# Rescheduling of the layer-1 attention step loop: placement of key, value, shift and maxima jobs, and PE interleaving of score matmuls with maxima matmuls

A Trainium2 kernel in raw Bass, reviewed for correctness before it was run.

## The reference

~~~python
import numpy as np
import jax
import jax.numpy as jnp
def _softmax(x, axis=-1):
    return jax.nn.softmax(x, axis=axis)
def _gelu(x):
    return jax.nn.gelu(x, approximate=True)
def _silu(x):
    return jax.nn.silu(x)
def _sigmoid(x):
    return jax.nn.sigmoid(x)
def _layernorm(x, axis=-1, eps=1e-05):
    m = jnp.mean(x, axis=axis, keepdims=True)
    v = jnp.var(x, axis=axis, keepdims=True)
    return (x - m) / jnp.sqrt(v + eps)
def _scatter_add(tgt, idx, src, axis=0):
    return tgt.at[idx].add(src)
def _segment_sum(src, seg, n):
    return jax.ops.segment_sum(src, seg, n)
kernel_name = 'mk_xattn_ffn_d2_seqx_r8_58f21c'
def setup_inputs(seed: int=0):
    np.random.seed(seed)
    _w = jnp.asarray
    def _rec_inputs():
        import jax
        import jax.numpy as jnp
        _rk = jax.random.key(seed)
        x = -0.0003929 + 0.9999 * jax.random.normal(jax.random.fold_in(_rk, 1), (4, 256, 256), jnp.float32)
        _lenS = 256 - jax.random.randint(jax.random.fold_in(_rk, 7), (4,), 0, max(1, 256 // 4) + 1, jnp.int32)
        _lenS2 = 1601 - jax.random.randint(jax.random.fold_in(_rk, 8), (4,), 0, max(1, 1601 // 4) + 1, jnp.int32)
        _ctx_2048P = jax.random.normal(jax.random.fold_in(_rk, 11), (4, 16, 256), jnp.float32)
        _ctx_2048c = jax.random.dirichlet(jax.random.fold_in(_rk, 511), 0.3 * jnp.ones((16,), jnp.float32), (4, 1601))
        _ctx_2048t = jnp.einsum('bsk,bkd->bsd', _ctx_2048c, _ctx_2048P)
        _ctx_2048t = _ctx_2048t * jax.lax.rsqrt(jnp.mean(jnp.square(_ctx_2048t)) + 1e-12) * 0.953939
        ctx_2048 = -1.39393e-06 + 0.999914 * (_ctx_2048t + 0.3 * jax.random.normal(jax.random.fold_in(_rk, 611), (4, 1601, 256), jnp.float32))
        itok_BxS_0_1023 = jax.random.randint(jax.random.fold_in(_rk, 12), (4, 256), 0, 128, jnp.int32)
        return (x, ctx_2048, itok_BxS_0_1023)
    x, ctx_2048, itok_BxS_0_1023 = _rec_inputs()
    def _L0_xattn_setup():
        import jax, jax.numpy as jnp
        import numpy as np
        B, Lq, Lk = (2, 512, 128)
        Q_DIM, KV_DIM = (256, 256)
        H, HD = (16, 128)
        KVC, QC, R = (64, 96, 64)
        LOOKBACK = 8
        NEG = -1e+30
        def _rope(x, L):
            half = x.shape[-1] // 2
            inv_freq = 1.0 / 10000.0 ** (jnp.arange(half, dtype=jnp.float32) / half)
            ang = jnp.arange(L, dtype=jnp.float32)[:, None] * inv_freq
            cos, sin = (jnp.cos(ang), jnp.sin(ang))
            x1, x2 = (x[..., :half], x[..., half:])
            return jnp.concatenate([x1 * cos - x2 * sin, x1 * sin + x2 * cos], axis=-1)
        key = jax.random.key(seed)
        ks = jax.random.split(key, 11)
        def w(k, shape, fan_in):
            return jax.random.normal(k, shape, jnp.float32) / np.sqrt(fan_in).astype(np.float32)
        return {'q': jax.random.normal(ks[0], (B, Lq, Q_DIM), jnp.float32), 'kv': jax.random.normal(ks[1], (B, Lk, KV_DIM), jnp.float32), 'seg_id': jnp.sort(jax.random.randint(ks[2], (B, Lq), 0, Lk), axis=-1), 'W_kvc': w(ks[3], (KV_DIM, KVC), KV_DIM), 'W_dq': w(ks[4], (Q_DIM, QC), Q_DIM), 'W_uq': w(ks[5], (QC, H * HD), QC), 'W_qr': w(ks[6], (QC, H * R), QC), 'W_uk': w(ks[7], (KVC, H * HD), KVC), 'W_kr': w(ks[8], (KVC, R), KVC), 'W_uv': w(ks[9], (KVC, H * HD), KVC), 'W_o': w(ks[10], (H * HD, Q_DIM), H * HD)}
    _L0_xattn_all = _L0_xattn_setup()
    _L0_xattn_in = {k: v for k, v in _L0_xattn_all.items() if k in ('W_kvc', 'W_dq', 'W_uq', 'W_qr', 'W_uk', 'W_kr', 'W_uv', 'W_o')}
    del _L0_xattn_all
    def _L0_ffn_setup():
        import jax, jax.numpy as jnp
        import numpy as np
        B, S, D, I, E, K = (4, 128, 256, 128, 8, 2)
        key = jax.random.key(seed)
        ks = jax.random.split(key, 7)
        def w(k, shape, fan_in):
            return jax.random.normal(k, shape, dtype=jnp.float32) * fan_in ** (-0.5)
        return {'hidden_states': jax.random.normal(ks[0], (B, S, D), dtype=jnp.float32), 'router_w': w(ks[1], (D, E), D), 'gate_up_w': w(ks[2], (E, D, 2 * I), D), 'down_w': w(ks[3], (E, I, D), I), 'shared_gate_w': w(ks[4], (D, I), D), 'shared_up_w': w(ks[5], (D, I), D), 'shared_down_w': w(ks[6], (I, D), I)}
    _L0_ffn_all = _L0_ffn_setup()
    _L0_ffn_in = {k: v for k, v in _L0_ffn_all.items() if k in ('router_w', 'gate_up_w', 'down_w', 'shared_gate_w', 'shared_up_w', 'shared_down_w')}
    del _L0_ffn_all
    def _L1_xattn_setup():
        import jax, jax.numpy as jnp
        import numpy as np
        NUM_HEADS = 16
        def _qdq(x):
            s = jnp.maximum(jnp.max(jnp.abs(x), axis=-1, keepdims=True) / 127.0, 1e-08)
            return jnp.clip(jnp.round(x / s), -127.0, 127.0) * s
        key = jax.random.key(seed)
        ks = jax.random.split(key, 8)
        B, N, M, D = (2, 512, 64, 256)
        w_std = 0.02
        return {'x': jax.random.normal(ks[0], (B, N, D), jnp.float32), 'cond': jax.random.normal(ks[1], (B, M, D), jnp.float32), 'wq': jax.random.normal(ks[2], (D, D), jnp.float32) * w_std, 'bq': jax.random.normal(ks[3], (D,), jnp.float32) * w_std, 'wkv': jax.random.normal(ks[4], (2 * D, D), jnp.float32) * w_std, 'bkv': jax.random.normal(ks[5], (2 * D,), jnp.float32) * w_std, 'wp': jax.random.normal(ks[6], (D, D), jnp.float32) * w_std, 'bp': jax.random.normal(ks[7], (D,), jnp.float32) * w_std}
    _L1_xattn_all = _L1_xattn_setup()
    _L1_xattn_in = {k: v for k, v in _L1_xattn_all.items() if k in ('wq', 'bq', 'wkv', 'bkv', 'wp', 'bp')}
    del _L1_xattn_all
    def _L1_ffn_setup():
        import jax, jax.numpy as jnp
        import numpy as np
        DIM = 256
        N_EXPERTS = 8
        TOP_K = 2
        key = jax.random.key(seed)
        ks = jax.random.split(key, 5)
        x = jax.random.normal(ks[0], (4, 512, DIM), dtype=jnp.float32)
        W_up = jax.random.normal(ks[1], (DIM, DIM), dtype=jnp.float32) * (1.0 / np.sqrt(DIM))
        W_down = jax.random.normal(ks[2], (DIM, DIM), dtype=jnp.float32) * (1.0 / np.sqrt(DIM))
        W_gate = jax.random.normal(ks[3], (N_EXPERTS, DIM), dtype=jnp.float32) * (1.0 / np.sqrt(DIM))
        W_expert = jax.random.normal(ks[4], (DIM, DIM), dtype=jnp.float32) * (1.0 / np.sqrt(DIM))
        return {'x': x, 'W_up': W_up, 'W_down': W_down, 'W_gate': W_gate, 'W_expert': W_expert}
    _L1_ffn_all = _L1_ffn_setup()
    _L1_ffn_in = {k: v for k, v in _L1_ffn_all.items() if k in ('W_up', 'W_down', 'W_gate', 'W_expert')}
    del _L1_ffn_all
    return {'x': x, 'ctx_2048': ctx_2048, 'itok_BxS_0_1023': itok_BxS_0_1023, 'L0_xattn_W_kvc': _L0_xattn_in['W_kvc'], 'L0_xattn_W_dq': _L0_xattn_in['W_dq'], 'L0_xattn_W_uq': _L0_xattn_in['W_uq'], 'L0_xattn_W_qr': _L0_xattn_in['W_qr'], 'L0_xattn_W_uk': _L0_xattn_in['W_uk'], 'L0_xattn_W_kr': _L0_xattn_in['W_kr'], 'L0_xattn_W_uv': _L0_xattn_in['W_uv'], 'L0_xattn_W_o': _L0_xattn_in['W_o'], 'L0_ffn_router_w': _L0_ffn_in['router_w'], 'L0_ffn_gate_up_w': _L0_ffn_in['gate_up_w'], 'L0_ffn_down_w': _L0_ffn_in['down_w'], 'L0_ffn_shared_gate_w': _L0_ffn_in['shared_gate_w'], 'L0_ffn_shared_up_w': _L0_ffn_in['shared_up_w'], 'L0_ffn_shared_down_w': _L0_ffn_in['shared_down_w'], 'L1_xattn_wq': _L1_xattn_in['wq'], 'L1_xattn_bq': _L1_xattn_in['bq'], 'L1_xattn_wkv': _L1_xattn_in['wkv'], 'L1_xattn_bkv': _L1_xattn_in['bkv'], 'L1_xattn_wp': _L1_xattn_in['wp'], 'L1_xattn_bp': _L1_xattn_in['bp'], 'L1_ffn_W_up': _L1_ffn_in['W_up'], 'L1_ffn_W_down': _L1_ffn_in['W_down'], 'L1_ffn_W_gate': _L1_ffn_in['W_gate'], 'L1_ffn_W_expert': _L1_ffn_in['W_expert']}
def reference(x, ctx_2048, itok_BxS_0_1023, L0_xattn_W_kvc, L0_xattn_W_dq, L0_xattn_W_uq, L0_xattn_W_qr, L0_xattn_W_uk, L0_xattn_W_kr, L0_xattn_W_uv, L0_xattn_W_o, L0_ffn_router_w, L0_ffn_gate_up_w, L0_ffn_down_w, L0_ffn_shared_gate_w, L0_ffn_shared_up_w, L0_ffn_shared_down_w, L1_xattn_wq, L1_xattn_bq, L1_xattn_wkv, L1_xattn_bkv, L1_xattn_wp, L1_xattn_bp, L1_ffn_W_up, L1_ffn_W_down, L1_ffn_W_gate, L1_ffn_W_expert):
    import jax
    import jax.numpy as jnp
    def _L0_xattn_ref(q, kv, seg_id, W_kvc, W_dq, W_uq, W_qr, W_uk, W_kr, W_uv, W_o):
        import jax, jax.numpy as jnp
        import numpy as np
        B, Lq, Lk = (2, 512, 128)
        Q_DIM, KV_DIM = (256, 256)
        H, HD = (16, 128)
        KVC, QC, R = (64, 96, 64)
        LOOKBACK = 8
        NEG = -1e+30
        def _rope(x, L):
            half = x.shape[-1] // 2
            inv_freq = 1.0 / 10000.0 ** (jnp.arange(half, dtype=jnp.float32) / half)
            ang = jnp.arange(L, dtype=jnp.float32)[:, None] * inv_freq
            cos, sin = (jnp.cos(ang), jnp.sin(ang))
            x1, x2 = (x[..., :half], x[..., half:])
            return jnp.concatenate([x1 * cos - x2 * sin, x1 * sin + x2 * cos], axis=-1)
        b, lq, _ = q.shape
        lk = kv.shape[1]
        kv_c = kv @ W_kvc
        q_c = q @ W_dq
        q_nope = (q_c @ W_uq).reshape(b, lq, H, HD).transpose(0, 2, 1, 3)
        q_rope = (q_c @ W_qr).reshape(b, lq, H, R).transpose(0, 2, 1, 3)
        k_nope = (kv_c @ W_uk).reshape(b, lk, H, HD)
        v = (kv_c @ W_uv).reshape(b, lk, H, HD)
        k_rope = kv_c @ W_kr
        q_rope = _rope(q_rope, lq)
        k_rope = _rope(k_rope, lk)
        scale = 1.0 / np.sqrt(HD + R).astype(np.float32)
        scores = (jnp.einsum('bhqd,bkhd->bhqk', q_nope, k_nope) + jnp.einsum('bhqr,bkr->bhqk', q_rope, k_rope)) * scale
        k_ids = jnp.arange(lk)[None, None, :]
        qs = seg_id[:, :, None]
        good = (k_ids <= qs) & (k_ids >= qs - LOOKBACK)
        scores = jnp.where(good[:, None, :, :], scores, NEG)
        attn = jax.nn.softmax(scores, axis=-1)
        out = jnp.einsum('bhqk,bkhd->bqhd', attn, v).reshape(b, lq, H * HD)
        return out @ W_o
    def _L0_ffn_ref(hidden_states, router_w, gate_up_w, down_w, shared_gate_w, shared_up_w, shared_down_w):
        import jax, jax.numpy as jnp
        import numpy as np
        B, S, D, I, E, K = (4, 128, 256, 128, 8, 2)
        Bb, Ss, Dd = hidden_states.shape
        x = hidden_states.reshape(-1, Dd)
        T = x.shape[0]
        shared = jax.nn.silu(x @ shared_gate_w) * (x @ shared_up_w) @ shared_down_w
        logits = x @ router_w
        top_val, top_idx = jax.lax.top_k(logits, K)
        probs = jnp.zeros_like(logits).at[jnp.arange(T)[:, None], top_idx].set(jax.nn.sigmoid(top_val))
        xin = probs.T[:, :, None] * x[None]
        gu = jnp.einsum('etd,edf->etf', xin, gate_up_w)
        gate, up = jnp.split(gu, 2, axis=-1)
        h = jax.nn.silu(gate) * up
        expert_out = jnp.einsum('eti,eid->etd', h, down_w)
        combined = shared + expert_out.sum(axis=0)
        return combined.reshape(Bb, Ss, Dd)
    def _L1_xattn_ref(x, cond, wq, bq, wkv, bkv, wp, bp):
        import jax, jax.numpy as jnp
        import numpy as np
        NUM_HEADS = 16
        def _qdq(x):
            s = jnp.maximum(jnp.max(jnp.abs(x), axis=-1, keepdims=True) / 127.0, 1e-08)
            return jnp.clip(jnp.round(x / s), -127.0, 127.0) * s
        B, N, C = x.shape
        M = cond.shape[1]
        H = NUM_HEADS
        Dh = C // H
        q = _qdq(x) @ _qdq(wq).T + bq
        kv = cond @ wkv.T + bkv
        k, v = jnp.split(kv, 2, axis=-1)
        q = q.reshape(B, N, H, Dh)
        k = k.reshape(B, M, H, Dh)
        v = v.reshape(B, M, H, Dh)
        scale = 1.0 / np.sqrt(Dh)
        attn = jax.nn.softmax(jnp.einsum('bnhd,bmhd->bhnm', q, k) * scale, axis=-1)
        o = jnp.einsum('bhnm,bmhd->bnhd', attn, v).reshape(B, N, C)
        out = _qdq(o) @ _qdq(wp).T + bp
        return out
    def _L1_ffn_ref(x, W_up, W_down, W_gate, W_expert):
        import jax, jax.numpy as jnp
        import numpy as np
        DIM = 256
        N_EXPERTS = 8
        TOP_K = 2
        logits = jnp.einsum('bsd,ed->bse', x, W_gate)
        routing_weights, selected_experts = jax.lax.top_k(logits, TOP_K)
        shared_out = jnp.einsum('bsd,od->bso', jax.nn.relu(jnp.einsum('bsd,od->bso', x, W_up)), W_down)
        rw = jax.nn.softmax(routing_weights, axis=-1)
        expert_out = jnp.einsum('bsd,do->bso', x, W_expert)
        moe_out = jnp.sum(rw, axis=-1, keepdims=True) * expert_out
        return shared_out + moe_out
    x = x + _L0_xattn_ref(_layernorm(x, axis=-1), ctx_2048, itok_BxS_0_1023, L0_xattn_W_kvc, L0_xattn_W_dq, L0_xattn_W_uq, L0_xattn_W_qr, L0_xattn_W_uk, L0_xattn_W_kr, L0_xattn_W_uv, L0_xattn_W_o)
    x = x + _L0_ffn_ref(_layernorm(x, axis=-1), L0_ffn_router_w, L0_ffn_gate_up_w, L0_ffn_down_w, L0_ffn_shared_gate_w, L0_ffn_shared_up_w, L0_ffn_shared_down_w)
    x = x + _L1_xattn_ref(_layernorm(x, axis=-1), ctx_2048, L1_xattn_wq, L1_xattn_bq, L1_xattn_wkv, L1_xattn_bkv, L1_xattn_wp, L1_xattn_bp)
    x = x + _L1_ffn_ref(_layernorm(x, axis=-1), L1_ffn_W_up, L1_ffn_W_down, L1_ffn_W_gate, L1_ffn_W_expert)
    return x
_drawn_inputs = setup_inputs
def setup_inputs(seed=0):
    import zlib
    import numpy as np
    out = dict(_drawn_inputs(seed))
    spreads = {}
    factors = {'L1_xattn_wq': 40.985,
     'L1_xattn_bq': 200.0,
     'L1_xattn_bkv': 8.0,
     'L1_xattn_bp': 3.826,
     'L1_ffn_W_gate': 200.0}
    for name, (base, spread) in spreads.items():
        noise = np.random.default_rng([zlib.crc32(name.encode()), seed]).standard_normal(out[name].shape)
        drawn = base * np.exp(spread * noise) if base else spread * noise
        out[name] = jnp.asarray(drawn.astype(out[name].dtype))
    for name, factor in factors.items():
        out[name] = (out[name] * factor).astype(out[name].dtype)
    return out
~~~

## The kernel before

This version passed the check below.

Parts that the change does not touch are left out, as marked.

~~~python
from contextlib import ExitStack
import numpy as np
import concourse.bass as bass
from concourse import mybir
F32 = mybir.dt.float32
BF16 = mybir.dt.bfloat16
I32 = mybir.dt.int32
U32 = mybir.dt.uint32
ACT = mybir.ActivationFunctionType
ALU = mybir.AluOpType
AX_X = mybir.AxisListType.X
P = 128
B, LQ, D = 4, 256, 256
KEYS = 1601
TOK = B * LQ
TILES = TOK // P
FC = D // P
H = 16
HD, KVC, QC, R = 128, 64, 96, 64
LOOKBACK = 8
K0 = 128
MASK = float(2.0 ** 99)
SCALE0 = float(1.0 / np.sqrt(HD + R).astype(np.float32))
E, I = 8, 128
HB = E + 1
DH = D // H
SCALE1 = float(1.0 / np.sqrt(DH))
KT = (KEYS + P - 1) // P
KLAST = KEYS - (KT - 1) * P
HALF = H // 2
STAGES = B * 2
QUADS = STAGES * 2
STEPS = QUADS * KT
STACK_Q = (0, 0, 1, 0, 2, 1)
STACK_K = (0, 1, 0, 2, 0, 1)
SROWS = len(STACK_Q) * DH
VW = DH + 1
CH = [(0, 401), (401, 400), (801, 400), (1201, 400)]
MAGIC = float(1.5 * 2 ** 23)
LN_EPS = 1e-5
def schedule():
    beside = {}
    def put(quad, kt, job):
        beside.setdefault((quad, kt), []).append(job)
    for quad in range(QUADS + 1):
        if quad + 1 < QUADS:
            for n in range(8 * len(CH)):
                put(quad, n // 3, ("max", quad + 1, n))
            put(quad, 12, ("shift", quad + 1))
        s = quad // 2
        if quad % 2 == 0 and 2 <= s + 1 < STAGES:
            for c in range(len(CH)):
                put(quad, c, ("k", s + 1, c))
            if (s + 1) % 2 == 0:
                for j in range((KT + 1) // 2):
                    put(quad, 4 + j, ("v", (s + 1) // 2, j))
        if quad >= 1:
            put(quad, 2, ("out", quad - 1))
        if quad >= 4 and quad % 4 == 0:
            for n in range(10):
                put(quad, 3 + n, ("tail", 2 * (quad // 4 - 1) + n // 5, n % 5))
    return beside
BESIDE = schedule()
def program(nc, x_in, ctx_in, ctx0_in, seg_in, ident_in, tabs_in, kk_in, ones_in, wkvc_in, wkr_in, wkrs_in,
            wdq_in, wuq_in, wuk_in, wqr_in, wqrs_in, wuv_in, wo_in, router_in, gu_in, sgu_in, down_in, sdown_in,
            wq_in, wp_in, wkv_in, bk_in, rows_in, wup_in, wdn_in, wex_in, wg_in, out):
    with ExitStack() as ctx:
        def sb(name, cols, dt=F32):
            return ctx.enter_context(nc.sbuf_tensor(name, [P, cols], dt))
        def sem(name):
            return ctx.enter_context(nc.semaphore(name))
        ps = ctx.enter_context(nc.psum_tensor("ps", [P, 8 * 512], F32))
        def bank(i, n=1):
            return ps[:, i * 512:(i + n) * 512]
        r1 = sb("r1", 13 * TOK)
        r2 = sb("r2", H * TOK // 2)
        r3 = sb("r3", 7168)
        r4 = sb("r4", FC * KEYS)
        r5 = sb("r5", 4096)
        r6 = sb("r6", 6912)
        x = sb("x", TILES * D)[:, :].rearrange("p (t d) -> p t d", t=TILES)
        ident = sb("ident", P)
        identb = sb("identb", P, BF16)
        wkvT = sb("wkvT", FC * 2 * D)[:, :].rearrange("p (c n) -> p c n", c=FC)
        bk = sb("bk", FC)
        rows = sb("rows", 5 * D)[:, :].rearrange("p (r d) -> p r d", r=5)
        BQ, BV, BP, SWQ, SWP = (rows[:, i, :] for i in range(5))
        wintT = sb("wintT", 2 * FC * D, BF16)[:, :].rearrange("p (m c n) -> p m c n", m=2, c=FC)
        router = sb("router", FC * E)[:, :].rearrange("p (c n) -> p c n", c=FC)
        kk = sb("kk", P)
        segi = sb("segi", TILES, I32)
        small = sb("small", 512)
        def qf(h):
            return r1[:, h * TOK:(h + 1) * TOK] if h < 13 else r6[:, 3584 + (h - 13) * TOK:3584 + (h - 12) * TOK]
        wuq = r2[:, 0:1536].rearrange("p (h n) -> p h n", h=H)
        wuk = r2[:, 1536:2560].rearrange("p (h n) -> p h n", h=H)
        wuv = r2[:, 2560:3584].rearrange("p (h n) -> p h n", h=H)
        wo = r2[:, 3584:7680].rearrange("p (h n) -> p h n", h=H)
        weff = r3[0:QC, 0:2048].rearrange("p (h n) -> p h n", h=H)
        wqrs = r3[0:QC, 2048:3072].rearrange("p (h n) -> p h n", h=H // 2)
        wuvo = r3[:, 3072:5120].rearrange("p (h n) -> p h n", h=H // 2)
        pT = r3[:, 5120:7168].rearrange("p (h n) -> p h n", h=H)
        ctx0 = r3[:, 5120:6144].rearrange("p (c n) -> p c n", c=FC)
        xnT = r5[:, 0:2048].rearrange("p (c t) -> p c t", c=FC)
        qcT = r5[0:QC, 2048:3072]
        tabs = r5[:, 3072:4096].rearrange("p (k t) -> p k t", k=4)
        sm = [r5[:, i * 2048:(i + 1) * 2048].rearrange("p (h n) -> p h n", h=H) for i in range(2)]
        kf0 = [r6[:, i * 512:(i + 1) * 512] for i in range(2)]
        kvtok = r6[:, 1024:1280].rearrange("p (b n) -> p b n", b=B)
        ropet = [r6[:, 1280 + i * 512:1792 + i * 512] for i in range(2)]
        olat = r6[:, 2304:3328].rearrange("p (h n) -> p h n", h=H // 2)
        maskb = [r6[:, 3328 + 64 * i:3392 + 64 * i].bitcast(BF16) for i in range(2)]
        wkvc = r4[:, 0:256].rearrange("p (c n) -> p c n", c=FC)
        wkr = r4[0:KVC, 256:384]
        wkrs = r4[0:KVC, 384:512]
        wdq = r4[:, 512:704].rearrange("p (c n) -> p c n", c=FC)
        wnat = r4[:, 1024:2048].rearrange("p (m c n) -> p m c n", m=2, c=FC)
        wmag = r4[:, 2048:3072].rearrange("p (m c n) -> p m c n", m=2, c=FC)
        wint = r4[:, 704:960].bitcast(BF16).rearrange("p (c n) -> p c n", c=FC)
        wint2 = sb("wint2", FC * D, BF16)[:, :].rearrange("p (c n) -> p c n", c=FC)
        xn = [sb(f"xn{i}", D) for i in range(2)]
# ... lines 122 to 173 left out
        kscr = nc.dram_tensor("kscr", (2, 3, P, KEYS), BF16, kind="Internal").ap()
        qscr = nc.dram_tensor("qscr", (3, D, TOK), BF16, kind="Internal").ap()
        ld_const, ld_x, ld_key, ld_q, ld_vo, ld_w1, ld_ctx, ld_ffn, ld_ffn1, ld_ones = (
            sem(n) for n in ("ld_const", "ld_x", "ld_key", "ld_q", "ld_vo", "ld_w1", "ld_ctx", "ld_ffn", "ld_ffn1",
                             "ld_ones"))
        dve_chain, act_chain, pool_chain = sem("dve_chain"), sem("act_chain"), sem("pool_chain")
        (m_mm, m_ev, kv_mm, kv_ev, rope_mm, rope_done, kvt_mm, kvt_ev, eps_rdy, rstd_rdy, xn_rdy, xnT_mm, xnT_ev,
# ... lines 181 to 192 left out
        (k_mm, k_ev, ks_a, ks_b, ks_c, kpart_rdy, k_wr, v_mm, v_ev, vone_rdy, mx_mm, mx_rdy, nst_rdy, sh_mm,
         sh_rdy, sc_mm, ex_rdy, av_mm, po_rdy, po_zero, ot_mm, o_rdy, oi_rdy, oiT_mm, oiT_ev, wp_mm, x3_rdy, x3T_mm,
         x3T_ev, up_mm, up_rdy, dtop_rdy, etop_rdy, y_mm, y_ev, y_rdy) = (sem(n) for n in (
             "k_mm", "k_ev", "ks_a", "ks_b", "ks_c", "kpart_rdy", "k_wr", "v_mm", "v_ev", "vone_rdy",
             "mx_mm", "mx_rdy", "nst_rdy", "sh_mm", "sh_rdy", "sc_mm", "ex_rdy", "av_mm", "po_rdy", "po_zero",
             "ot_mm", "o_rdy", "oi_rdy", "oiT_mm", "oiT_ev", "wp_mm", "x3_rdy", "x3T_mm", "x3T_ev", "up_mm",
             "up_rdy", "dtop_rdy", "etop_rdy", "y_mm", "y_ev", "y_rdy"))
# ... lines 200 to 205 left out
        def _(sp):
# ... lines 207 to 222 left out
            sp.wait_ge(x1_rdy, TILES)
            load(ld_ones, (kst[SROWS:SROWS + 3], ones_in))
            load(ld_ffn, (gu, gu_in), (sgu, sgu_in), (down[:, 0:E, :], down_in), (down[:, E, :], sdown_in))
            def stack_keys(s):
# ... lines 227 to 232 left out
                if s >= 2:
                    sp.wait_ge(sc_mm, 2 * KT * (s - 1))
                for g, j in enumerate(STACK_K):
                    sp.dma_start(kst[g * DH:(g + 1) * DH, s % 2], kscr[s % 2, j].rearrange("(h d) k -> d h k", d=DH))\
                        .then_inc(k_stk[s % 2], 16)
            stack_keys(0)
            stack_keys(1)
            sp.wait_ge(k_mm, 2 * len(CH))
            sp.wait_ge(v_mm, (KT + 1) // 2)
            load(ld_ctx, (ctxT, ctx_in[1]))
# ... lines 243 to 259 left out
            def store(b):
                for t in (2 * b, 2 * b + 1):
                    sp.wait_ge(y_rdy, t + 1)
                    sp.dma_start(out[t * P:(t + 1) * P, :], y[t % 2][:, :]).then_inc(stored[t % 2], 16)
            for s in range(2, STAGES):
                stack_keys(s)
                if s % 2 == 1 and s // 2 + 1 < B:
                    sp.wait_ge(k_mm, len(CH) * (s + 1))
                    sp.wait_ge(v_mm, (KT + 1) // 2 * (s // 2 + 1))
                    load(ld_ctx, (ctxT, ctx_in[s // 2 + 1]))
# ... lines 270 to 275 left out
        def _(pool):
# ... lines 277 to 313 left out
            for t in range(TILES + 2):
# ... lines 315 to 323 left out
                if t >= 2:
                    split_queries(t - 2)
            for s in range(2, STAGES):
                split_keys(s)
                if s % 2 == 1:
# ... lines 329 to 335 left out
        def _(pe):
# ... lines 337 to 397 left out
            for hf in range(2):
                at = slice(hf * 512, (hf + 1) * 512)
                for h in range(H):
                    n = hf * H + h
                    if n >= 4:
                        pe.wait_ge(qa_ev, n - 3)
                    else:
                        pe.wait_ge(m_ev, 3 + n)
                    mm(bank(n % 4), weff[:, h, :], qcT[:, at], start=True, stop=True).then_inc(qa_mm, 1)
# ... lines 407 to 470 left out
            def keys(s, c, bnk):
                a, n = CH[c]
                for k in range(FC):
                    last = mm(bank(bnk)[:, 0:n], wkvT[:, k, (s % 2) * P:(s % 2 + 1) * P], ctxT[:, k, a:a + n],
                              start=k == 0, stop=k == FC - 1)
                last.then_inc(k_mm, 1)
            def values(b, j, bnk):
                for i in range(2 * j, min(2 * j + 2, KT)):
                    n = P if i < KT - 1 else KLAST
                    for k in range(FC):
                        last = mm(bank(bnk)[0:n, (i % 2) * D:(i % 2 + 1) * D], ctxT[:, k, i * P:i * P + n],
                                  wkvT[:, k, D:2 * D], start=k == 0, stop=k == FC - 1)
                last.then_inc(v_mm, 1)
            NV = (KT + 1) // 2
# ... lines 485 to 487 left out
            for s in range(2):
                for c in range(len(CH)):
                    if len(done) >= 2:
                        pe.wait_ge(*done[-2])
                    keys(s, c, 6 + len(done) % 2)
                    done.append((k_ev, len(CH) * s + c + 1))
            for j in range(NV):
                pe.wait_ge(*done[-2])
                values(0, j, 6 + len(done) % 2)
                done.append((v_ev, j + 1))
            def turn_h(t):
                pe.wait_ge(xn_rdy, TILES + 1 + t + max(0, t - 2))
                if t == 0:
                    pe.wait_ge(v_ev, NV)
# ... lines 502 to 504 left out
            def gate_up(t, c):
# ... lines 506 to 508 left out
                if n >= 4:
                    pe.wait_ge(hid_rdy, n - 3)
                w = gu[:, :, c * 512:(c + 1) * 512] if c < 4 else sgu
                for k in range(FC):
                    last = mm(bank(n % 4)[:, 0:w.shape[2]], hT[t % 2][:, k, :], w[:, k, :], start=k == 0,
# ... lines 514 to 538 left out
                pe.wait_ge(lg_rdy, min(t + 3, TILES))
                if t >= 1:
                    pe.wait_ge(q1T_ev, t)
                for c in range(FC):
                    last = nc.tensor.transpose(bank(7).bitcast(BF16)[:, c * P:(c + 1) * P],
                                               xq[t % 2][:, c * P:(c + 1) * P], identb[:, :])
                last.then_inc(xqT_mm, 1)
            def project_q(t):
                pe.wait_ge(xqT_ev, t + 1)
                for k in range(FC):
                    last = mm(bank(7)[:, 0:D], xqT[:, k, :], wintT[:, 0, k, :], start=k == 0, stop=k == FC - 1)
                last.then_inc(q1_mm, 1)
            def turn_q(t):
                pe.wait_ge(q1_rdy, t + 1)
                for c in range(FC):
                    last = nc.tensor.transpose(bank(7)[:, c * P:(c + 1) * P], qtok[:, c * P:(c + 1) * P], ident[:, :])
                last.then_inc(q1T_mm, 1)
            pe.wait_ge(ld_ffn, 64)
            for t in range(TILES + 2):
                if t < TILES:
                    if t >= 3:
                        pe.wait_ge(q1T_ev, t - 2)
                    turn_h(t)
                    gate_up(t, 0)
                    route(t)
                    gate_up(t, 1)
                if 1 <= t <= TILES:
                    combine(t - 1)
                if t >= 2:
                    turn_xq(t - 2)
                if t < TILES:
                    gate_up(t, 2)
                if t >= 2:
                    project_q(t - 2)
                if t < TILES:
                    gate_up(t, 3)
                if t >= 2:
                    turn_q(t - 2)
                if t < TILES:
                    gate_up(t, 4)
            taken = [(q1T_ev, TILES)]
            def bank7(reader, value):
                pe.wait_ge(*taken[0])
                taken[0] = (reader, value)
            def max_scores(quad, n):
                b, s, u, c = quad // 4, quad // 2, n // len(CH), n % len(CH)
                h = 4 * (quad % 4) + u // 2
                ca = 8 * len(CH) * quad + n
                if n == 0:
                    pe.wait_ge(k_stk[s % 2], 96 * (s // 2 + 1))
                    pe.wait_ge(q_stk[b], 96)
                if ca >= 2:
                    pe.wait_ge(mx_rdy, ca - 1)
                a, m = CH[c]
                q0 = b * LQ + (u % 2) * P
                mm(bank(ca % 2)[:, 0:m], qst[0:SROWS, h, q0:q0 + P], kst[0:SROWS, s % 2, h % HALF, a:a + m],
                   start=True, stop=True).then_inc(mx_mm, 1)
            def shift(quad):
                bank7(sh_rdy, quad + 1)
                pe.wait_ge(nst_rdy, quad + 1)
                tb = bank(7).bitcast(BF16)
                for u in range(8):
                    last = nc.tensor.transpose(tb[SROWS:SROWS + 3, u * P:(u + 1) * P], nst[quad % 2][:, u, :],
                                               identb[:, :])
                last.then_inc(sh_mm, 1)
            def scores(quad, kt):
                i, b, s = KT * quad + kt, quad // 4, quad // 2
                n = P if kt < KT - 1 else KLAST
                if kt == 0:
                    pe.wait_ge(sh_rdy, quad + 1)
                if i == 0:
                    pe.wait_ge(ld_ones, 16)
                if i >= 2:
                    pe.wait_ge(ex_rdy, i - 1)
                for k in range(4):
                    h = 4 * (quad % 4) + k
                    last = mm(bank(2 + 2 * (i % 2), 2)[0:n, k * LQ:(k + 1) * LQ],
                              kst[0:SROWS + 3, s % 2, h % HALF, kt * P:kt * P + n],
                              qst[0:SROWS + 3, h, b * LQ:(b + 1) * LQ], start=True, stop=True)
                last.then_inc(sc_mm, 1)
            def weigh(i):
                quad, kt = i // KT, i % KT
                b = quad // 4
                n = P if kt < KT - 1 else KLAST
                pe.wait_ge(ex_rdy, i + 1)
                if kt == 0:
                    pe.wait_ge(v_ev, NV * (b + 1))
                    if quad >= 1:
                        pe.wait_ge(po_rdy, quad)
                if i == 0:
                    pe.wait_ge(vone_rdy, 1)
                    pe.wait_ge(po_zero, 1)
                for k in range(4):
                    h = 4 * (quad % 4) + k
                    last = mm(bank(6)[32 * k:32 * k + VW, 0:LQ], vx[0:n, b % 2, kt, h, :],
                              pr[i % 3][0:n, k * LQ:(k + 1) * LQ], start=kt == 0, stop=kt == KT - 1,
                              skip_group_check=True)
                last.then_inc(av_mm, 1)
            def turn_out(quad):
                bank7(o_rdy, quad + 1)
                pe.wait_ge(po_rdy, quad + 1)
                for q in range(2):
                    last = nc.tensor.transpose(bank(7)[:, q * P:(q + 1) * P], poS[quad % 2][:, q * P:(q + 1) * P],
                                               ident[:, :])
                last.then_inc(ot_mm, 1)
            def tail(t, part):
                if part == 0:
                    bank7(oiT_ev, t + 1)
                    pe.wait_ge(oi_rdy, t + 1)
                    for c in range(FC):
                        last = nc.tensor.transpose(bank(7).bitcast(BF16)[:, c * P:(c + 1) * P],
                                                   xq[t % 2][:, c * P:(c + 1) * P], identb[:, :])
                    last.then_inc(oiT_mm, 1)
                if part == 1:
                    bank7(x3_rdy, t + 1)
                    pe.wait_ge(oiT_ev, t + 1)
                    for k in range(FC):
                        last = mm(bank(7)[:, 0:D], xqT[:, k, :], wintT[:, 1, k, :], start=k == 0, stop=k == FC - 1)
                    last.then_inc(wp_mm, 1)
                if part == 2:
                    bank7(x3T_ev, t + 1)
                    pe.wait_ge(x3_rdy, t + 1)
                    pe.wait_ge(xn_rdy, 3 * TILES + t + 1)
                    for c in range(FC):
                        last = nc.tensor.transpose(bank(7)[:, c * P:(c + 1) * P],
                                                   xn[t % 2][:, c * P:(c + 1) * P], ident[:, :])
                    last.then_inc(x3T_mm, 1)
                if part == 3:
                    bank7(up_rdy, t + 1)
                    pe.wait_ge(x3T_ev, t + 1)
                    if t == 0:
                        pe.wait_ge(ld_ffn1, 64)
                    for f in range(FC):
                        for k in range(FC):
                            mm(bank(7)[:, f * P:(f + 1) * P], wup[:, k, f * P:(f + 1) * P], hT[0][:, k, :],
                               start=k == 0, stop=k == FC - 1)
                    for k in range(FC):
                        last = mm(bank(7)[:, D:D + E], hT[0][:, k, :], wg[:, k, :], start=k == 0, stop=k == FC - 1)
                    last.then_inc(up_mm, 1)
                if part == 4:
                    bank7(y_ev, t + 1)
                    pe.wait_ge(up_rdy, t + 1)
                    for k in range(FC):
                        mm(bank(7)[:, 0:D], upT[:, k, :], wdn[:, k, :], start=k == 0, stop=k == FC - 1)
                    for k in range(FC):
                        last = mm(bank(7)[:, D:2 * D], hT[0][:, k, :], wex[:, k, :], start=k == 0, stop=k == FC - 1)
                    last.then_inc(y_mm, 1)
            def beside(quad, kt):
                for what, *a in BESIDE.get((quad, kt), []):
                    if what == "max":
                        max_scores(*a)
                    elif what == "shift":
                        shift(*a)
                    elif what == "k":
                        s, c = a
                        bank7(k_ev, len(CH) * s + c + 1)
                        if c == 0:
                            pe.wait_ge(ld_ctx, 16 * (s // 2 + 1))
                        keys(s, c, 7)
                    elif what == "v":
                        b, j = a
                        bank7(v_ev, NV * b + j + 1)
                        values(b, j, 7)
                    elif what == "out":
                        turn_out(*a)
                    elif what == "tail":
                        tail(*a)
            for n in range(8 * len(CH)):
                max_scores(0, n)
            shift(0)
            for quad in range(QUADS):
                for kt in range(KT):
                    scores(quad, kt)
                    if quad or kt:
                        weigh(KT * quad + kt - 1)
                    beside(quad, kt)
            weigh(STEPS - 1)
            for kt in range(KT):
                beside(QUADS, kt)
        @block.scalar
        def _(act):
            fn = nc.scalar.activation
            act.wait_ge(kv_mm, 1)
            fn(kf0[1][0:KVC, :], bank(6)[0:KVC, :], ACT.Copy).then_inc(kv_ev, 1)
            fn(kf0[0][KVC:P, :], bank(6)[KVC:P, :], ACT.Copy).then_inc(kv_ev, 1)
            act.wait_ge(kvt_mm, 1)
            fn(kvtok, bank(5)[:, 0:B * KVC].rearrange("p (b n) -> p b n", b=B), ACT.Copy).then_inc(kvt_ev, 1)
            act.wait_ge(ld_q, 96)
            for g in range(2):
                act.wait_ge(m_mm, g + 1)
                src = bank(g)[0:QC, :].rearrange("p (h n) -> p h n", h=8)
                fn(weff[:, 8 * g:8 * g + 8:2, R:P], src[:, 0::2, :], ACT.Copy)
                fn(weff[:, 8 * g + 1:8 * g + 8:2, 0:KVC], src[:, 1::2, :], ACT.Copy).then_inc(m_ev, 1)
            for t in range(TILES):
                act.wait_ge(xnT_mm, t + 1)
                fn(xnT[:, :, t * P:(t + 1) * P], bank(2 + t % 2)[:, 0:D].rearrange("p (c t) -> p c t", c=FC),
                   ACT.Copy).then_inc(xnT_ev, 1)
            for hf in range(2):
                act.wait_ge(qc_mm, hf + 1)
                fn(qcT[:, hf * 512:(hf + 1) * 512], bank(4 - hf)[0:QC, :], ACT.Copy).then_inc(qc_ev, 1)
            for m in range(2):
                act.wait_ge(wt_mm, m + 1)
                fn(wintT[:, m], bank(6 + m).bitcast(BF16)[:, 0:2 * D].rearrange("p (c n) -> p c n", c=FC),
                   ACT.Copy).then_inc(wt_ev, 1)
            act.wait_ge(sw_mm, 1)
            act.wait_ge(ld_w1, 96)
            fn(rows[:, 3:5, :], bank(5).rearrange("p (r d) -> p r d", r=2), ACT.Copy).then_inc(sw_ev, 1)
            for g in range(4):
                act.wait_ge(m_mm, 3 + g)
                fn(wuvo[:, 2 * g:2 * g + 2, :], bank(g).rearrange("p (h n) -> p h n", h=2), ACT.Copy)\
                    .then_inc(m_ev, 1)
            act.wait_ge(m_ev, 6)
            for t in range(TILES + 1):
                if t < TILES:
                    act.wait_ge(s_sub, t + 1)
                    fn(sm[t % 2], sm[t % 2], ACT.Exp, scale=SCALE0).then_inc(s_exp, 1)
                if t >= 1:
                    for g in range(4):
                        act.wait_ge(pt_mm, 4 * (t - 1) + g + 1)
                        if t >= 2 and g == 0:
                            act.wait_ge(pv_mm, 2 * (t - 1))
                        elif t == 1 and g == 0:
                            act.wait_ge(kv_mm, 1)
                        fn(pT[:, 4 * g:4 * g + 4, :], bank(4 + g % 2).rearrange("p (h n) -> p h n", h=4), ACT.Copy)\
                            .then_inc(pt_ev, 1)
            def keys_bias(s, c, bnk):
                a, n = CH[c]
                act.wait_ge(k_mm, len(CH) * s + c + 1)
                if c == 0 and s == 0:
                    act.wait_ge(pt_mm, 4 * TILES)
                elif c == 0:
                    act.wait_ge(kpart_rdy, s)
                fn(kf[:, a:a + n], bank(bnk)[:, 0:n], ACT.Identity, bias=bk[:, s % 2:s % 2 + 1]).then_inc(k_ev, 1)
            NV = (KT + 1) // 2
            def values_copy(b, j, bnk):
                act.wait_ge(v_mm, NV * b + j + 1)
                if b >= 2 and j == 0:
                    act.wait_ge(av_mm, 4 * KT * (b - 1))
                n = P if j < NV - 1 else KLAST
                tiles = 2 if 2 * j + 2 <= KT else 1
                fn(vx[0:n, b % 2, 2 * j:2 * j + tiles, :, 0:DH],
                   bank(bnk)[0:n, 0:tiles * D].rearrange("p (k h n) -> p k h n", k=tiles, h=H), ACT.Copy)\
                    .then_inc(v_ev, 1)
            n = 0
            for s in range(2):
                for c in range(len(CH)):
                    keys_bias(s, c, 6 + n % 2)
                    n += 1
# ... lines 787 to 790 left out
            def silu(t, c):
# ... lines 792 to 798 left out
                if c < 4:
                    for e in range(2):
                        fn(sg[n % 2][:, e, :], src[:, e * 2 * I:e * 2 * I + I], ACT.Silu,
                           scale=probs[t % 2][:, 2 * c + e:2 * c + e + 1]).then_inc(silu_rdy, 1)
                else:
                    fn(sg[n % 2][:, 0, :], src[:, 0:I], ACT.Silu).then_inc(silu_rdy, 1)
            act.wait_ge(k_wr, 96)
            for t in range(TILES + 2):
# ... lines 807 to 813 left out
                if 1 <= t <= TILES:
                    for g in range(3):
                        n = 3 * (t - 1) + g
                        act.wait_ge(ht_mm, n + 1)
                        if g == 0 and t >= 2:
                            act.wait_ge(dn_mm, t - 1)
                        e = min(4, HB - 4 * g)
# ... lines 821 to 836 left out
                if t < TILES:
                    silu(t, 4)
            def beside(quad, kt):
                for what, *a in BESIDE.get((quad, kt), []):
                    if what == "shift":
                        shift_rows(*a)
                    elif what == "k":
                        keys_bias(*a, 7)
                    elif what == "v":
                        values_copy(*a, 7)
                    elif what == "tail":
                        t, part = a
                        if part == 0:
                            act.wait_ge(oiT_mm, t + 1)
                            if t >= 1:
                                act.wait_ge(wp_mm, t)
                            else:
                                act.wait_ge(q1_mm, TILES)
                            fn(xqT, bank(7).bitcast(BF16)[:, 0:D].rearrange("p (c t) -> p c t", c=FC), ACT.Copy)\
# ... lines 856 to 865 left out
            def shift_rows(quad):
# ... lines 867 to 870 left out
                fn(qst[SROWS:SROWS + 3, h:h + 4, b * LQ:(b + 1) * LQ],
                   bank(7).bitcast(BF16)[SROWS:SROWS + 3, :].rearrange("p (h t) -> p h t", h=4), ACT.Copy)\
                    .then_inc(sh_rdy, 1)
            def out_copy(quad):
                act.wait_ge(av_mm, KT * (quad + 1))
# ... lines 876 to 879 left out
            act.wait_ge(dn_mm, TILES)
            for quad in range(QUADS + 1):
                for kt in range(KT):
                    if quad < QUADS:
                        i = KT * quad + kt
                        n = P if kt < KT - 1 else KLAST
                        act.wait_ge(sc_mm, i + 1)
                        if i >= 3:
                            act.wait_ge(av_mm, i - 2)
                        fn(pr[i % 3][0:n, :], bank(2 + 2 * (i % 2), 2)[0:n, :], ACT.Exp, scale=SCALE1)\
                            .then_inc(ex_rdy, 1)
                    if kt == 0 and quad >= 1:
                        out_copy(quad - 1)
                    beside(quad, kt)
        @block.vector
        def _(dve):
# ... lines 896 to 912 left out
            def quantise(src, amax, rscale, scale, mag, into, done):
                link(v.tensor_reduce(amax, src, AX_X, ALU.max, apply_absolute_value=True))
                link(v.tensor_scalar(scale, amax, float(np.float32(1) / np.float32(127)), 1e-8, ALU.mult, ALU.max))
                link(v.reciprocal(rscale, scale))
                link(v.tensor_scalar(mag, src, rscale, 127.0, ALU.mult, ALU.min))
                link(v.tensor_scalar(mag, mag, -127.0, MAGIC, ALU.max, ALU.add))
                v.tensor_scalar(into, mag, -MAGIC, None, ALU.add).then_inc(done, 1)
            link(v.memset(neghalf, -0.5))
# ... lines 921 to 940 left out
            for m in range(2):
                for o in range(FC):
                    n = 2 * m + o
                    quantise(wnat[:, m, o, :], wam[:, n:n + 1], wrs[:, n:n + 1], wsc[:, n:n + 1], wmag[:, m, o, :],
                             (wint, wint2)[m][:, o, :], wint_rdy if o == FC - 1 else dve_chain)
                    if o < FC - 1:
                        chain[0] += 1
# ... lines 948 to 971 left out
            for t in range(TILES + 1):
                if t < TILES:
# ... lines 974 to 976 left out
                    s4 = bank(0, 4).rearrange("p (h n) -> p h n", h=H)
                    link(v.tensor_reduce(mx0, s4, AX_X, ALU.max))
                    if t >= 2:
                        dve.wait_ge(pt_mm, 4 * (t - 1))
# ... lines 981 to 985 left out
                if t >= 1:
                    for j in range(2):
                        dve.wait_ge(pv_mm, 2 * (t - 1) + j + 1)
                        if t >= 2 and j == 0:
                            dve.wait_ge(ao_mm, t - 1)
                        v.tensor_copy(olat[:, 4 * j:4 * j + 4, :], bank(6).rearrange("p (h n) -> p h n", h=4))\
# ... lines 992 to 1001 left out
            def split_keys(s):
                dve.wait_ge(k_ev, len(CH) * (s + 1))
                if s >= 1:
                    dve.wait_ge(k_wr, 48 * s)
# ... lines 1006 to 1010 left out
            def route(t):
                dve.wait_ge(rt_mm, t + 1)
                v.tensor_copy(lg, bank(7)[:, 0:E]).then_inc(lg_rdy, 1)
                dve.wait_ge(lg_rdy, t + 1)
                link(v.max(top8, lg))
                link(v.max_index(top8i[:, :], top8, lg))
                link(v.tensor_copy(idf, top8i[:, :]))
# ... lines 1018 to 1025 left out
            def hidden(t, c):
                n = 5 * t + c
                dve.wait_ge(silu_rdy, 9 * t + min(2 * c + 2, HB))
                if c == 0 and t >= 2:
                    dve.wait_ge(ht_mm, 3 * (t - 1))
                src = bank(n % 4)
                if c < 4:
                    for e in range(2):
                        k = 2 * c + e
                        last = v.scalar_tensor_tensor(out=hid[t % 2][:, k, :], in0=src[:, (2 * e + 1) * I:(2 * e + 2) * I],
                                                      scalar=probs[t % 2][:, k:k + 1], in1=sg[n % 2][:, e, :],
                                                      op0=ALU.mult, op1=ALU.mult)
                else:
                    last = v.tensor_tensor(hid[t % 2][:, E, :], src[:, I:2 * I], sg[n % 2][:, 0, :], ALU.mult)
                last.then_inc(hid_rdy, 1)
# ... lines 1041 to 1078 left out
            def max_chunk(quad, n):
                m = CH[n % len(CH)][1]
                ca = 8 * len(CH) * quad + n
                dve.wait_ge(mx_mm, ca + 1)
                v.tensor_reduce(mxc[quad % 2][:, n:n + 1], bank(ca % 2)[:, 0:m], AX_X, ALU.max).then_inc(mx_rdy, 1)
                if n == 8 * len(CH) - 1:
                    dve.wait_ge(mx_rdy, ca + 1)
                    link(v.tensor_reduce(mx1, mxc[quad % 2].rearrange("p (u c) -> p u c", u=8), AX_X, ALU.max))
                    if quad >= 2:
                        dve.wait_ge(sh_mm, quad - 1)
# ... lines 1089 to 1109 left out
            def tail(t, part):
                if part == 0 and t % 2 == 0:
                    out_quant(t)
                    out_quant(t + 1)
# ... lines 1114 to 1124 left out
                if part == 3:
                    dve.wait_ge(up_mm, t + 1)
                    if t >= 1:
                        dve.wait_ge(y_mm, t)
                    link(v.tensor_scalar(upT, bank(7)[:, 0:D].rearrange("p (c t) -> p c t", c=FC), 0.0, None, ALU.max))
                    v.tensor_copy(lg1, bank(7)[:, D:D + E]).then_inc(up_rdy, 1)
                    dve.wait_ge(up_rdy, t + 1)
                    link(v.max(top1, lg1))
                    v.tensor_tensor(dtop, top1[:, 1:2], top1[:, 0:1], ALU.subtract).then_inc(dtop_rdy, 1)
                    dve.wait_ge(etop_rdy, t + 1)
# ... lines 1135 to 1147 left out
            v.memset(bank(6), 0.0).then_inc(po_zero, 1)
            for n in range(8 * len(CH)):
                max_chunk(0, n)
            for quad in range(QUADS + 1):
                for kt in range(KT):
                    for what, *a in BESIDE.get((quad, kt), []):
                        if what == "max":
                            max_chunk(*a)
                        elif what == "k" and a[1] == len(CH) - 1:
                            split_keys(a[0])
                        elif what == "out":
                            out_norm(*a)
                        elif what == "tail":
                            tail(*a)
def kernel(**inputs):
# ... lines 1163 to 1206 left out
    for name, val in vals.items():
        val = np.ascontiguousarray(val)
        arrays[f"in_{name}_dram"] = val
        args.append(nc.dram_tensor(f"in_{name}_dram", val.shape, mybir.dt.from_np(val.dtype),
                                   kind="ExternalInput").ap())
    args.append(nc.dram_tensor("out_0_dram", (TOK, D), F32, kind="ExternalOutput").ap())
# ... lines 1213 to 1216 left out
~~~

## The change

The change spreads the PE work of the layer-1 attention more evenly. The score matmuls of a step are issued in two halves, with matmuls for the next quad's row maxima placed before, between and after them, so that PE has work while the vector engine reduces and the scalar engine exponentiates. The key projection of each stage moves one quad earlier, so that its split, scratch write and reload finish well before the maxima need it. The value projection is split over two quads, and the shift moves to key tile 11.

~~~diff
--- before.py
+++ after.py
@@ -44,17 +44,17 @@
         beside.setdefault((quad, kt), []).append(job)
     for quad in range(QUADS + 1):
         if quad + 1 < QUADS:
             for n in range(8 * len(CH)):
-                put(quad, n // 3, ("max", quad + 1, n))
-            put(quad, 12, ("shift", quad + 1))
-        s = quad // 2
-        if quad % 2 == 0 and 2 <= s + 1 < STAGES:
+                put(quad, n * 10 // (8 * len(CH)), ("max", quad + 1, n))
+            put(quad, 11, ("shift", quad + 1))
+        s = (quad + 3) // 2
+        if quad % 2 == 1 and 2 <= s < STAGES:
             for c in range(len(CH)):
-                put(quad, c, ("k", s + 1, c))
-            if (s + 1) % 2 == 0:
+                put(quad, 3 + c, ("k", s, c))
+            if s % 2 == 0:
                 for j in range((KT + 1) // 2):
-                    put(quad, 4 + j, ("v", (s + 1) // 2, j))
+                    put(quad + j // 4, (8 + j) if j < 4 else j, ("v", s // 2, j))
         if quad >= 1:
             put(quad, 2, ("out", quad - 1))
         if quad >= 4 and quad % 4 == 0:
             for n in range(10):
@@ -600,23 +600,25 @@
                 for u in range(8):
                     last = nc.tensor.transpose(tb[SROWS:SROWS + 3, u * P:(u + 1) * P], nst[quad % 2][:, u, :],
                                                identb[:, :])
                 last.then_inc(sh_mm, 1)
-            def scores(quad, kt):
+            def scores(quad, kt, first):
                 i, b, s = KT * quad + kt, quad // 4, quad // 2
                 n = P if kt < KT - 1 else KLAST
-                if kt == 0:
-                    pe.wait_ge(sh_rdy, quad + 1)
-                if i == 0:
-                    pe.wait_ge(ld_ones, 16)
-                if i >= 2:
-                    pe.wait_ge(ex_rdy, i - 1)
-                for k in range(4):
+                if first == 0:
+                    if kt == 0:
+                        pe.wait_ge(sh_rdy, quad + 1)
+                    if i == 0:
+                        pe.wait_ge(ld_ones, 16)
+                    if i >= 2:
+                        pe.wait_ge(ex_rdy, i - 1)
+                for k in (first, first + 1):
                     h = 4 * (quad % 4) + k
                     last = mm(bank(2 + 2 * (i % 2), 2)[0:n, k * LQ:(k + 1) * LQ],
                               kst[0:SROWS + 3, s % 2, h % HALF, kt * P:kt * P + n],
                               qst[0:SROWS + 3, h, b * LQ:(b + 1) * LQ], start=True, stop=True)
-                last.then_inc(sc_mm, 1)
+                if first == 2:
+                    last.then_inc(sc_mm, 1)
             def weigh(i):
                 quad, kt = i // KT, i % KT
                 b = quad // 4
                 n = P if kt < KT - 1 else KLAST
@@ -682,10 +684,10 @@
                         mm(bank(7)[:, 0:D], upT[:, k, :], wdn[:, k, :], start=k == 0, stop=k == FC - 1)
                     for k in range(FC):
                         last = mm(bank(7)[:, D:2 * D], hT[0][:, k, :], wex[:, k, :], start=k == 0, stop=k == FC - 1)
                     last.then_inc(y_mm, 1)
-            def beside(quad, kt):
-                for what, *a in BESIDE.get((quad, kt), []):
+            def beside(jobs):
+                for what, *a in jobs:
                     if what == "max":
                         max_scores(*a)
                     elif what == "shift":
                         shift(*a)
@@ -707,15 +709,21 @@
                 max_scores(0, n)
             shift(0)
             for quad in range(QUADS):
                 for kt in range(KT):
-                    scores(quad, kt)
+                    jobs = BESIDE.get((quad, kt), [])
+                    maxima = [j for j in jobs if j[0] == "max"]
+                    beside(maxima[0:1])
+                    scores(quad, kt, 0)
+                    beside(maxima[1:2])
+                    scores(quad, kt, 2)
+                    beside(maxima[2:3])
                     if quad or kt:
                         weigh(KT * quad + kt - 1)
-                    beside(quad, kt)
+                    beside(maxima[3:] + [j for j in jobs if j[0] != "max"])
             weigh(STEPS - 1)
             for kt in range(KT):
-                beside(QUADS, kt)
+                beside(BESIDE.get((QUADS, kt), []))
         @block.scalar
         def _(act):
             fn = nc.scalar.activation
             act.wait_ge(kv_mm, 1)
~~~

## The check

The check is the build for the chip, then a run in the instruction-level simulator with its race detector on. The run must end, and the outputs must be finite and agree with the reference within bounds. The ways it can end:

A. it passes
B. a data race: two accesses to the same memory (SBUF, PSUM or DRAM) that nothing orders, a PSUM bank conflict among them
C. a semaphore race: a wait that different increments can meet, or an increment or clear that is not ordered with a wait and can change what the wait sees
D. deadlock or hang: instructions wait on each other for ever, whether the build finds the cycle, the simulator stops, or the run times out
E. NaN or inf turns up in an output or on the way
F. wrong values: finite, but they differ from the reference by more than the check allows
G. a read of memory that was never written or still holds another tile's data, or an access out of bounds
H. the build refuses the kernel: no space, an operand or instruction that the hardware rules do not allow, or a check of the builder such as low-precision accumulation
I. the chip stops the program with an error

## The review, before the run

**Schedule coverage.** `n * 10 // 32` puts the 32 maxima at kt 0 to 9, three per step and four at kt 0 and 5, in order of n. Odd quads 1, 3, 5, 7, 9, 11 give stages 2 to 7, four chunks each at kt 3 to 6. Stages 2, 4, 6 give batches 1 to 3, with j 0–3 at kt 8–11 and j 4–6 at kt 4–6 of the next quad. Every job is placed once.

**Order across engines.** PE runs maxima in list order, then non-maxima in list order. ACT and DVE walk the same lists. The spilled `v` jobs stand before `max` in their lists, but DVE ignores `v` and ACT ignores `max`. At kt 11 of quads 1, 5, 9 both PE and ACT see shift, then v. Tails sit only in quads 4, 8, 12, 16, so the spill never meets them. The `bank7` chain stays consistent.

**Split scores.** Half 0 writes bank 2 or 4 and half 2 writes bank 3 or 5. The wait `ex_rdy, i - 1` in half 0 covers both halves. `sc_mm` rises once per step, on the last matmul of half 2, so ACT's `sc_mm, i + 1` and SP's `2 * KT * (s - 1)` keep their meaning. The maxima between the halves use banks 0 and 1 only, guarded by `mx_rdy, ca - 1`.

**Maxima ahead of scores and weigh (deadlock).** The first two maxima of a step need only DVE reductions from earlier steps, apart from the `k_stk` and `q_stk` waits at kt 0. The third needs the first reduction of this step, which follows DVE's non-max jobs of the previous step. Those wait on PE and ACT work already issued. At kt 6 `split_keys` needs `k_ev` from chunk 3, issued by PE in that step, before the third maximum of kt 7. No DVE job there needs the weigh that now follows.

**`k_stk` wait before scores.** `max_scores(2s, 0)` runs at step (2s−1, 0). `stack_keys(s)` needs `sc_mm` 2·13·(s−1), the end of quad 2s−3, and keys from quad 2s−3. Both precede it. A store of batch b waits for the tail in quad 4b+4. In any placement the old loop could bear, that tail is fully issued before the stall.

**kst and kscr reuse.** `kst[s % 2]` is overwritten only after all scores of stage s−2; the maxima of that stage end in quad 2s−4. Scratch `kscr[s % 2]` was read for stage s−2; PE waited on that `k_stk` at (2s−5, 0), before issuing keys(s) at (2s−3, 3). Through `k_ev` and the split this orders the new scratch write.

**kf and the parts.** `act.wait_ge(kpart_rdy, s)` needs the split at quad 2s−5. `k_wr, 48 * s` needs the stage s−1 write, also from about quad 2s−5. Both have slack.

**ctxT.** Keys(4) at (5, 3) wait for `ld_ctx` 48. That load waits for `k_mm` 16 (quad 3), `v_mm` 14 (quad 2, kt 6) and 52 score steps (end of quad 3). Keys(6) at (9, 3) follow the same pattern. No cycle.

**vx.** Batch 2 writes half 0 at (5, 8) after `av_mm` 52, and batch 3 writes half 1 at (9, 8) after `av_mm` 104. Batch 1 is complete in quad 2 and first read in quad 4.

**Shift at kt 11.** The last maximum is at kt 9, so `nst_rdy` does not depend on later PE work. ACT writes rows 96–98 of the next quad's heads, which no current matmul reads.

**Numerics.** Every matmul keeps its operands, and the weigh accumulation order is unchanged.

**Least trusted place.** The maxima with the `k_stk` wait now precede scores and weigh, while the SP store placement and the Pool tail bodies are in omitted lines. Overlays of kf and the key parts are also hidden. However, keys at (2s−3, 3) still follow the same `k_stk` and `q_stk` waits as the old slot.

Chances: A 0.88, B 0.04, C 0.01, D 0.04, E 0.005, F 0.01, G 0.005, H 0.005, I 0.005.

Forecast: A

## The result

The version passed the check.

## Which parts matter

Each of these was run through the same check:

- the change without its part at lines 48 to 56 (from `put(quad, n // 3, ("max", quad + 1, n))`) of the kernel before: passed the check
- the change without its part at lines 618 to 618 (from `last.then_inc(sc_mm, 1)`) of the kernel before: failed with a data race ("PsumBankConflict: PSUM bank conflict (core 0): Activation READ(ps) and the earlier PE WRITE(ps) both use PSUM bank 3, partitions 0-31, and nothing orders them: the earlier instruction is PE instruction #900 and engine Activation is only synchronized with PE instructions through #897. Two engines may not access one 2048-byte PSUM bank within the same 32-partition quadrant at the same time, reads included and whether or not their bytes overlap (here partitions 0-127 on PE and 0-127 on Activation): the bank is one single-ported RAM per partition and the har")

## Why

**The score count.** This place is settled by a run. Each step's scores now come from two calls, and ACT reads both of the step's banks at once in `fn(pr[i % 3][0:n, :], bank(2 + 2 * (i % 2), 2)[0:n, :], ACT.Exp, scale=SCALE1)` after `act.wait_ge(sc_mm, i + 1)`. That wait is right only if `sc_mm` rises once per step, after the last matmul. `if first == 2:` before `last.then_inc(sc_mm, 1)` ensures it.

Without that part the check failed with a data race: Activation's read and PE's write shared bank 3, and Activation was synchronised only through PE instruction #897, not #900. By count, at i = 0 half 0 writes columns 0 to 511 (bank 2) and half 2 writes 512 to 1023 (bank 3). With two increments per step the value 1 already stands after half 0, so the exponential may start while bank 3 is being written. The report names no trip, but bank 3 is what half 2 of an even step writes.

The same slip would let `pe`'s doubled count satisfy SP's `sp.wait_ge(sc_mm, 2 * KT * (s - 1))` after about half the steps, so `kst[s % 2]` could be replaced under its readers. Not run: the check stopped at the PSUM conflict.

**Writing the score banks again.** `pe.wait_ge(ex_rdy, i - 1)` stands only in half 0. PE issues half 2 later in its own order, so the wait that step i - 2 has been read covers both banks. As the loop stands the wait is already met there: `weigh(i - 2)`, which PE issues before step i's scores, waits for the same value of `ex_rdy`. Neither wait was removed in a run.

**Maxima between the halves.** They write `bank(ca % 2)`, banks 0 and 1, while scores use 2 to 5, `weigh` 6 and the other jobs 7. `pe.wait_ge(mx_rdy, ca - 1)` protects each reuse. The first two maxima of a step wait for reductions of earlier steps (at kt 0, those of the previous quad's kt 9 or of the opening loop); the third waits for the first of the same step. PE has by then issued what the vector engine's earlier jobs need, such as `turn_out` at kt 2 before the third maximum of kt 3. No wait in the lines shown points forward.

**The new slots.** `n * 10 // (8 * len(CH))` gives four maxima at kt 0 and 5 and three at the other steps up to 9, so `put(quad, 11, ("shift", quad + 1))` follows the last. Stages 2 to 7 get their keys in quads 1 to 11, kt 3 to 6. Values spill to quads 2, 6 and 10, where no key or tail job stands, and at kt 11 PE and ACT both meet the shift before the value job. So the `bank7` order is the same on both engines.

Stage s's keys stand at (2s - 3, 3); the `k_stk` wait for them is at (2s - 1, 0). SP's reload needs 26(s - 1) steps, the end of quad 2s - 3, which lies before that wait.

**What the runs separate.** With the old placement and the new interleaving the check also passed. So correctness does not depend on the new slots, and the interleaving holds under both schedules.

**Not settled.** The SP store placement, the Pool loop and the aliasing of `kf` and the key parts are partly in lines left out. For them the pass is the evidence, not a count. Which other waits are load-bearing was not run, and no run shows whether the change is faster.

## On a chip

No chip run or timing is shown, so the gain from the interleaving stays open. The Trainium skill, PSUM — Partial Sum Buffer, says the chip does not arbitrate two engines on one bank and quadrant but raises an error and mostly returns wrong data; the simulator found no such pair in this version, and that finding rests on the simulator alone.

## The review in hindsight

The forecast was right. The step that decided it is "`sc_mm` rises once per step, on the last matmul of half 2, so ACT's `sc_mm, i + 1` and SP's `2 * KT * (s - 1)` keep their meaning". The run without the guard confirms that this is a place where a small slip breaks the kernel, and with the conflict that the two bank numbers given there predict.

The review named another place as the least trusted: the maxima with the `k_stk` wait ahead of scores. It worked that order out from the shown lines and left the SP stores and Pool bodies as an open remainder. The run with the old placement does not weaken that: the maxima still stood before the scores there, and it passed too.

The slot counts hold on recount: four maxima at kt 0 and 5, keys for stages 2 to 7 on odd quads, spilled values on quads 2, 6 and 10. The review did not say what a doubled count would do, which is the one consequence the runs show.

## What to carry to other kernels

When one producer block is split into several calls, count the semaphore increments per trip and compare them with every waiter's formula, not only the nearest. If the consumer reads the whole result and its wait counts one increment per trip, the increment belongs after the last piece; a run without that guard failed with a PSUM bank conflict. Write down which bank each piece fills, because an early signal exposes the banks of the later pieces; surplus increments also add up, so at later trips the wait can pass before any piece is written.
